# A change to a kernel

A Trainium2 kernel in raw Bass. Each change is traced through the code before it is run; then its result is given, and at the end why.

## The inputs

From the reference program:

~~~python
kernel_name = 'mk_gnn_ffn_d2_gnn_r8_99e1e2'
~~~

The reference program's inputs, by name, type and shape:

~~~text
x: float32 [1250, 512]
src: int32 [20000]
dst: int32 [20000]
L0_gnn_W: float32 [512, 1536]
L0_ffn_gate_w: float32 [512, 8]
L0_ffn_w1: float32 [8, 512, 256]
L0_ffn_w2: float32 [8, 256, 256]
L0_ffn_w3: float32 [8, 256, 512]
L0_ffn_n1: float32 [8, 256]
L0_ffn_n2: float32 [8, 256]
L1_gnn_W: float32 [512, 512]
L1_gnn_b: float32 [512]
L1_gnn_gamma: float32 [512]
L1_gnn_beta: float32 [512]
L1_ffn_w_gating: float32 [512, 6]
L1_ffn_gamma: float32 [512]
L1_ffn_w1: float32 [6, 512, 256]
L1_ffn_w2: float32 [6, 256, 512]
~~~

## The kernel

This version passes the check below. Parts that the changes do not touch are left out, as marked.

~~~python
import math
from contextlib import ExitStack
import concourse.bass as bass
from concourse import mybir
F32 = mybir.dt.float32
BF16 = mybir.dt.bfloat16
I32 = mybir.dt.int32
U32 = mybir.dt.uint32
U16 = mybir.dt.uint16
ALU = mybir.AluOpType
ACT = mybir.ActivationFunctionType
X_AXIS = mybir.AxisListType.X
N, E = 1250, 20000
P, T = 125, 10
D, C = 512, 4
HEADS, DH = 8, 64
# ... lines 17 to 29 left out
TM = 128
E0, H0, K0 = 8, 256, 2
MT0 = (K0 * N + E0 * (TM - 1)) // TM
E1, H1 = 6, 256
MT1 = (N + E1 * (TM - 1)) // TM
LANES = 3
LN_EPS, RMS_EPS, GATE_EPS = 1e-5, 1e-6, 1e-9
# ... lines 37 to 40 left out
KPIECES = ((0, 417), (417, 834), (834, N))
PAIRS = HEADS // 2
# ... lines 43 to 50 stand in the diff
def gnn_moe_kernel(nc, x, src, dst, L0_gnn_W, L0_ffn_gate_w, L0_ffn_w1, L0_ffn_w2, L0_ffn_w3,
                   L0_ffn_n1, L0_ffn_n2, L1_gnn_W, L1_gnn_b, L1_gnn_gamma, L1_gnn_beta,
# ... lines 53 to 61 stand in the diff
            return ctx.enter_context(nc.sbuf_tensor(name, shape, dt))
        def sem(name):
            return ctx.enter_context(nc.semaphore(name))
        X = sb("X", [P, T, D])
        XN = sb("XN", [P, T, D])
        XT = sb("XT", [128, C, N])
        R_W = sb("R_W", [128, 6144])
        R_B = sb("R_B", [128, 22500])
        R_A = sb("R_A", [128, 7680])
# ... lines 71 to 93 left out
        zero_rows = R_B[:, 17000:17512]
# ... lines 95 to 99 left out
        N1B = R_W[:, 0:2048]
        N2B = R_W[:, 2048:4096]
# ... lines 102 to 106 left out
        rowsA, rowsAT, hid1, norm1, norm1T = (ring(0, 512, 3), ring(1536, 512, 2), ring(2560, 256, 2),
                                              ring(3072, 256, 3), ring(3840, 256, 2))
        hid2, norm2, norm2T, madeA = ring(4352, 256, 2), ring(4864, 256, 2), ring(5376, 256, 2), ring(5888, 512, 3)
# ... lines 110 to 123 left out
        rows = [R_A[0:P, D * n:D * n + D] if n < 12 else R_B[0:P, D * (n - 12):D * (n - 12) + D]
                for n in range(K0 * T)]
        count_rows = [R_B[0:P, 14308 + N * k:14308 + N * k + N] for k in range(5)]
        ident = sb("ident", [128, 128])
# ... lines 128 to 144 left out
        mv = sb("mv", [128, T, 2])
        rstd = sb("rstd", [128, T])
        half_pow = sb("half_pow", [128, T])
        before = sb("before", [128, 128])
        ones = sb("ones", [128, 128])
        gate_w = sb("gate_w", [128, C, 8])
        logits = R_A[0:P, 6900:6980].rearrange("p (a b) -> p a b", a=10)
        top = R_A[0:P, 6980:7060].rearrange("p (a b) -> p a b", a=10)
        top_i = R_A[0:P, 7060:7140].bitcast(U32).rearrange("p (a b) -> p a b", a=10)
        pick = R_A[0:P, 7140:7160].rearrange("p (a b) -> p a b", a=10)
        iota8 = sb("iota8", [P, 8])
        iotaT = sb("iotaT", [1, MT0])
        mask = R_A[0:P, 7160:7400].rearrange("p (a b c) -> p a b c", a=3, b=10)
        place = R_A[0:128, 7400:7480].rearrange("p (a b) -> p a b", a=10)
        cnt = sb("cnt", [128, 5, 8])
        cnt_i = sb("cnt_i", [128, 8], I32)
        owner = R_B[0:1, 12288:12288 + 8 * MT0].rearrange("p (t e) -> p t e", e=8)
        owner_f = sb("owner_f", [1, MT0])
        owner_i = sb("owner_i", [1, MT0], I32)
        slot_f = sb("slot_f", [P, 2, T])
        slot = sb("slot", [P, 2, T], I32)
        gates = sb("gates", [P, 4, T])
        sq = [R_B[:, 12544 + H0 * k:12544 + H0 * k + H0] for k in range(LANES)]
        ssum = sb("ssum", [128, LANES])
        rms = sb("rms", [128, LANES])
# ... lines 170 to 176 stand in the diff
            packed_out unpacked_out ct_made ln_made ln_masked
            ct_turned ct_moved counts_out0 counts_out1
            dve_chain ln_stat ln_rstd xn_made xt_turned xt_moved
# ... lines 180 to 186 stand in the diff
            hg_stat hg_rstd hg_shift hg_gelu
            unit_rms xg_made gate1_in w1b_in w2b_in gam_in log1_made g1_step g1_exp rank1_made deg_out_made
# ... lines 189 to 191 left out
        s = {n: sem(n) for n in names.split()}
        rows_in = [sem(f"rows_in{k}") for k in range(T)]
# ... lines 194 to 199 stand in the diff
        logs_out = [s["logs_out0"], s["logs_out1"]]
        xs_in = [s["xs_in0"], s["xs_in1"], s["xs_in2"]]
        y_out = [s["y_out0"], s["y_out1"], s["y_out2"]]
        G0 = MT0 // LANES
        @block.sync
        def _(sp):
# ... lines 206 to 208 left out
            sp.dma_start(X[112:P, :, :], x_rows[112:P]).then_inc(S("x_in"), 16)
            for k in range(5):
                sp.dma_start(X[0:112, 2 * k:2 * k + 2, :], x_rows[0:112, 2 * k:2 * k + 2, :])\
                  .then_inc(count_rows_in[k], 16)
            for part, done in ((1, S("w_in")), (0, S("wq_in")), (2, S("wq_in"))):
                sp.dma_start(Wqkv[:, :, part * D:part * D + D],
                             L0_gnn_W[:, part * D:part * D + D].rearrange("(c p) n -> p c n", c=C)).then_inc(done, 16)
            def move(dest, source, done):
                for a, z in SHARES:
                    sp.dma_start(dest[a:z], source[a:z]).then_inc(done, 16)
# ... lines 219 to 228 stand in the diff
                move(logs_d[:, b * P:b * P + P].rearrange("(i p) d -> p i d", p=P), ln_stage[b % 2], logs_out[b % 2])
            def load_logs(i):
                if i > 1:
                    sp.wait_ge(S("z_made"), 6 * PAIRS * (i - 1))
                move(LNB[i % 2], logs_d[i * P:i * P + P, :], logs_in[i % 2])
            for done in logs_out:
                sp.wait_ge(done, 16 * T)
            load_logs(0)
# ... lines 237 to 264 stand in the diff
                    if wait is not None:
                        sp.wait_ge(turned, wait)
                    sp.dma_start(xs[k][:, :], slots[bass.ds(t * TM, TM), :]).then_inc(ins[k], 16)
                def store(t, k, g):
                    sp.wait_ge(moved, g * LANES + k + 1)
                    sp.dma_start(made[bass.ds(t * TM, TM), :], ys[k][:, :]).then_inc(outs[k], 16)
# ... lines 271 to 276 left out
                        store(g * LANES + k, k, g)
                if meanwhile is not None:
# ... lines 279 to 297 stand in the diff
                if t == 4:
                    load_counts()
# ... lines 300 to 303 left out
            sp.wait_ge(S("y_made"), MT0)
            sp.wait_ge(rows_in[T - 1], 16 * K0)
            move(CS_C, counts_d[2 * C * P:N, :].rearrange("(i p) d -> p i d", p=P), S("counts_in2"))
            for v, dest in ((L1_gnn_b, BIAS), (L1_gnn_gamma, GAMMA), (L1_gnn_beta, BETA)):
                sp.dma_start(dest, v.partition_broadcast(128)).then_inc(S("vec_in"), 16)
            sp.wait_ge(S("agg_made"), 1)
            for e in range(E1):
# ... lines 311 to 317 stand in the diff
            for e in range(E1):
                sp.dma_start(W2B[:, e, :].rearrange("p (c n) -> p c n", c=2),
                             L1_ffn_w2[e].rearrange("(c p) n -> p c n", c=2)).then_inc(S("w2b_in"), 16)
            sp.wait_ge(S("rows1_out"), 16 * T)
            mix_loads(slots1_d, made1_d, MT1 // LANES, xs_in, S("z_turned"), y_out, S("yy_moved"))
            for i in range(T):
# ... lines 324 to 330 stand in the diff
            pe.wait_ge(S("idx_step"), 5)
# ... lines 332 to 344 left out
            def count_tile(k, first, last):
                pe.matmul(bank(0, P, 512), oh_dst[:, k, :], oh_src[:, k, 0:512], start=first, stop=last,
                          skip_group_check=True)
# ... lines 348 to 435 left out
            def route(i, n_exp):
                for c in range(C):
                    ins = pe.matmul(bank(2, P, n_exp, 8 * i), XT[:, c, i * P:i * P + P],
                                    gate_w[:, c, 0:n_exp], start=c == 0, stop=c == C - 1,
                                    skip_group_check=True)
                return ins
            def row_turner(made0, n0, source, n_exp=0):
                def turn_row(i):
# ... lines 444 to 449 left out
                    if n_exp and i:
                        pe.wait_ge(S("xt_moved"), n0 + i)
                        route(i - 1, n_exp)
                return turn_row
            def turn_rows(made0, n0, source, n_exp=0):
                turn_row = row_turner(made0, n0, source, n_exp)
                for i in range(T):
                    turn_row(i)
            pe.wait_ge(S("ct_moved"), 3 * T)
            pe.wait_ge(S("qkv_moved"), 32)
# ... lines 460 to 467 stand in the diff
            def scores(u, thirds):
                i, j = u // PAIRS, u % PAIRS
                for t in thirds:
                    a, z = KPIECES[t]
                    g = 3 * u + t
                    for h in range(2):
                        r = DH * h
                        above_zero(pe, S("z_made"), 2 * (g - 2) + h + 1 if g > 1 else 0)
                        pe.matmul(bank(2 * h + g % 2, P, z - a), QT[r:r + DH, j, i * P:i * P + P],
                                  KT[r:r + DH, j, a:z], start=True, stop=True).then_inc(S("s_made"), 1)
            def turn_weights(u):
                for b in range(BLOCKS):
                    n = ring_at(u, b)
                    release_ring(n - 3)
                    for k in range(4):
                        h, kt = (4 * b + k) // T, (4 * b + k) % T
                        pe.wait_ge(S("p_made"), 2 * u + h + 1)
                        ins = pe.transpose(bank(4 + n % 3, P, P, k * P), SC[u % 2][h][:, kt * P:kt * P + P],
                                           ident[0:P, 0:P])
                    ins.then_inc(S("p_turned"), 1)
            def weigh_values(u):
# ... lines 489 to 494 stand in the diff
                    for h in range(2):
# ... lines 496 to 499 left out
                ins.then_inc(S("o_made"), 1)
            def turn_output(u):
                pe.wait_ge(S("ot_moved"), u + 1)
                above_zero(pe, S("x_added"), 2 * u)
                pe.transpose(bank(7, P, 128, 256), OT[u % 2], ident[:, :]).then_inc(S("ot_turned"), 1)
            scores(0, (0, 1, 2))
# ... lines 506 to 533 stand in the diff
                for c in range(n):
                    ins = pe.transpose(bank(bk, 128, rows_, c * rows_), source[:, c * 128:c * 128 + 128],
# ... lines 536 to 664 left out
        def _(act):
# ... lines 666 to 690 left out
            def move_projected(n):
                b = bank(5 + n % 3)
                act.wait_ge(S("qkv_made"), n + 1)
                if n < 24:
                    part, j, (a, z) = 1 - n // 12, n % 4, PIECES[n // 4 % 3]
                    act.activation((KT if part else QT)[:, j, a:z], b[:, 0:z - a], ACT.Copy,
                                   scale=1.0 if part else DH ** -0.5).then_inc(S("qkv_moved"), 1)
# ... lines 698 to 738 left out
            def row_mover(n0):
                def move_row(i):
                    act.wait_ge(S("xt_turned"), n0 + i + 1)
                    act.activation(XT[:, :, i * P:i * P + P],
# ... lines 743 to 752 stand in the diff
                               scale=-1.0, accum_out=den[:, 2 * (u % 2) + h:2 * (u % 2) + h + 1])\
                   .then_inc(S("p_made"), 1)
            def move_block(u, b):
                act.wait_ge(S("p_turned"), BLOCKS * u + b + 1)
                above_zero(act, S("o_made"), u - 1)
# ... lines 758 to 763 stand in the diff
                act.activation(OT[u % 2], bank(7, 128, P), ACT.Copy).then_inc(S("ot_moved"), 1)
            move_projected(32)
# ... lines 766 to 782 stand in the diff
                act.wait_ge(S("xs_turned"), t + 1)
                above_zero(act, S("h1_made"), t - 1)
                act.activation(rowsAT[t % 2], bank(t % 2), ACT.Copy).then_inc(S("xs_moved"), 1)
            def first_gelu(t):
                act.wait_ge(S("h1_made"), t + 1)
                above_zero(act, S("n1_made"), t - 1)
                act.activation(hid1[t % 2], bank(2, TM, H0), ACT.Gelu).then_inc(S("g1_made"), 1)
# ... lines 790 to 851 left out
        def _(pool):
            c = [0]
            def link(ins):
                c[0] += 1
                ins.then_inc(S("pool_chain"), 1)
                pool.wait_ge(S("pool_chain"), c[0])
# ... lines 858 to 862 left out
            link(pool.iota(tile_off[:, :], [[P, T]], base=0, channel_multiplier=0,
                           allow_small_or_imprecise_dtypes=True))
# ... lines 865 to 868 left out
            pool.iota(span_tmp[:, 0, :], [[1, 2], [2, 80]], base=0, channel_multiplier=0,
                      allow_small_or_imprecise_dtypes=True)
            pool.iota(span_tmp[:, 1, :], [[1, 2], [2, 80]], base=int(BIG), channel_multiplier=0,
# ... lines 872 to 885 stand in the diff
                link(pool.tensor_scalar(r, mv[0:P, i, 1:2], 1.0, LN_EPS, ALU.mult, ALU.add))
                if scale is None:
                    pool.tensor_tensor(r, r, half_pow[0:P, 0:1], ALU.pow).then_inc(made, 1)
                else:
                    link(pool.tensor_tensor(r, r, half_pow[0:P, 0:1], ALU.pow))
# ... lines 891 to 904 stand in the diff
            pool.tensor_tensor(inv_in[:, :], inv_in[:, :], half_pow[0:P, :], ALU.pow)
            pool.tensor_tensor(inv_out[:, :], inv_out[:, :], half_pow[0:P, :], ALU.pow).then_inc(S("degi_made"), 1)
            def inverse_rms(k, squares, n, made):
                pool.wait_ge(squares, n)
                pool.tensor_tensor(rms[:, k:k + 1], ssum[:, k:k + 1], half_pow[:, 0:1], ALU.pow).then_inc(made, 1)
# ... lines 910 to 914 left out
            for k in range(LANES):
                pool.wait_ge(y_out[k], 16 * (MT0 // LANES))
            pool.wait_ge(S("y_made"), MT0)
            for i in range(T + 4):
                if i > 3:
# ... lines 920 to 932 stand in the diff
                pool.tensor_tensor(q, q, half_pow[0:P, 0:1], ALU.pow).then_inc(S("unit_rms"), 1)
# ... lines 934 to 951 left out
        def _(dve):
            c = [0]
            def link(ins):
                c[0] += 1
                ins.then_inc(S("dve_chain"), 1)
                dve.wait_ge(S("dve_chain"), c[0])
# ... lines 958 to 996 left out
            link(dve.tensor_reduce(ctl_f[:, T:T + 1], bank(7, 1, T, 336), X_AXIS, ALU.min))
            dve.tensor_copy(ctl[:, 0:T + 1], ctl_f[:, 0:T + 1]).then_inc(S("ctl_ready"), 1)
# ... lines 999 to 1014 stand in the diff
                    dve.wait_ge(S("x_in"), 16)
                if i % 2 == 0:
                    dve.wait_ge(count_rows_in[i // 2], 16)
                c[0] += 1
                summed[i] = c[0]
                dve.bn_stats(stats[0:P, i, :], X[:, i, :]).then_inc(S("dve_chain"), 1)
            def first_moments(i):
                dve.wait_ge(S("dve_chain"), summed[i])
                dve.bn_aggr(mv[0:P, i, :], stats[0:P, i, :]).then_inc(S("ln_stat"), 1)
# ... lines 1024 to 1136 left out
            def inverse_den(u):
# ... lines 1138 to 1142 left out
                dve.scalar_tensor_tensor(rden[:, two], neg_max[:, two], -0.1 * NEG, rden[:, two],
                                         ALU.is_lt, ALU.mult).then_inc(S("rden_made"), 1)
            def add_output(u):
                i, j = u // PAIRS, u % PAIRS
                dve.wait_ge(S("ot_turned"), u + 1)
                dve.wait_ge(S("rden_made"), 2 * u + 2)
                for h in range(2):
                    xa = X[:, i, (2 * j + h) * DH:(2 * j + h) * DH + DH]
# ... lines 1151 to 1156 stand in the diff
                   .then_inc(S("deg_out_made"), 1)
            for done in counts_out:
# ... lines 1159 to 1185 stand in the diff
                link(ins)
# ... lines 1187 to 1210 stand in the diff
                for i in range(1, T):
                    link(dve.tensor_tensor(place[:, i, :], place[:, i - 1, :], tot[:, i - 1, :], ALU.add))
                link(dve.tensor_tensor(cnt[:, 0, :], place[:, T - 1, :], tot[:, T - 1, :], ALU.add))
                link(dve.tensor_scalar(cnt_i[:, :], cnt[:, 0, :], float(TM - 1), None, ALU.add))
                link(dve.tensor_scalar(cnt_i[:, :], cnt_i[:, :], 7, None, ALU.logical_shift_right))
                link(dve.tensor_copy(cnt[:, 1, :], cnt_i[:, :]))
                link(dve.memset(cnt[:, 4, :], 1.0))
                link(dve.tensor_tensor_scan(cnt[:, 2, :], cnt[:, 4, :], cnt[:, 1, :], 0.0, ALU.mult, ALU.add))
                link(dve.tensor_tensor(cnt[:, 3, :], cnt[:, 2, :], cnt[:, 1, :], ALU.subtract))
                link(dve.tensor_scalar(cnt[:, 3, :], cnt[:, 3, :], float(TM), None, ALU.mult))
                link(dve.tensor_tensor(place[0:P, :, :], place[0:P, :, :],
                                       bank(3, P, 8 * T).rearrange("p (i e) -> p i e", e=8), ALU.add))
                link(dve.tensor_tensor(place[0:P, :, :], place[0:P, :, :],
                                       cnt[0:P, 3:4, :].to_broadcast([P, T, 8]), ALU.add))
                for k, m in enumerate(masks):
                    link(dve.tensor_tensor(logits[:, :, :], m, place[0:P, :, :], ALU.mult))
                    link(dve.tensor_reduce(slot_f[:, k, :], logits[:, :, :], X_AXIS, ALU.add))
                    link(dve.tensor_copy(slot[:, k, :], slot_f[:, k, :]))
                link(dve.tensor_tensor(owner[:, 0:tiles, :], iotaT[:, 0:tiles].unsqueeze(2).to_broadcast([1, tiles, 8]),
                                       cnt[0:1, 2:3, :].to_broadcast([1, tiles, 8]), ALU.is_ge))
                link(dve.tensor_reduce(owner_f[:, 0:tiles], owner[:, 0:tiles, :], X_AXIS, ALU.add))
# ... lines 1232 to 1239 stand in the diff
                hidden_of[t] = dve.value_load(owner_i[0:1, t:t + 1], min_val=0, max_val=E0 - 1) * H0
                dve.wait_ge(S("g1_made"), t + 1)
# ... lines 1242 to 1277 left out
            def add_rows(i, n, gate, nth):
                dve.scalar_tensor_tensor(X[:, i, :], rows[n], gate, X[:, i, :],
# ... lines 1280 to 1286 stand in the diff
                dve.wait_ge(rows_in[i], 16 * K0)
                for k in range(K0):
# ... lines 1289 to 1302 left out
            def scale_shift(j):
# ... lines 1304 to 1307 left out
                dve.scalar_tensor_tensor(HG[j % 3], HG[j % 3], rstd[0:P, j:j + 1], BETA[0:P, :],
                                         ALU.mult, ALU.add).then_inc(S("hg_shift"), 1)
            def add_layer(j):
                dve.wait_ge(S("hg_gelu"), j + 1)
# ... lines 1312 to 1318 stand in the diff
                dve.wait_ge(S("unit_rms"), j + 1)
                dve.wait_ge(S("xn_made"), 2 * T + j + 1)
# ... lines 1321 to 1323 left out
                dve.scalar_tensor_tensor(XN[:, j, :], XM[j], inv_out[:, j:j + 1], GAM1[0:P, :],
                                         ALU.mult, ALU.mult).then_inc(S("xg_made"), 1)
# ... lines 1326 to 1381 left out
def kernel(**inputs):
# ... lines 1383 to 1388 left out
    for name in _INS:
        a = _np.ascontiguousarray(inputs[name])
        arrays[f"in_{name}_dram"] = a
        args.append(nc.dram_tensor(f"in_{name}_dram", a.shape, _mybir.dt.from_np(a.dtype), kind="ExternalInput").ap())
    for i, (shape, dtype) in enumerate(_OUTS):
        dt = _mybir.dt.from_np(_np.dtype(dtype))
        args.append(nc.dram_tensor(f"out_{i}_dram", shape, dt, kind="ExternalOutput").ap())
# ... lines 1396 to 1398 left out
~~~

## The check

Each version is built for the chip and then run in the instruction-level simulator with its race detector on. The run must end, and the outputs must be finite and agree with the reference within bounds. A version can fail by a data race, a semaphore race, a deadlock, NaN or inf, wrong values, a read of memory that it has not written, or a refusal by the build. The simulator fills memory that was never written with NaN and refuses most reads of bytes that still belong to an earlier tile.

## Change 1, to the kernel above

~~~diff
--- before.py
+++ after.py
@@ -43,8 +43,21 @@
 UNITS = T * PAIRS
 BLOCKS = 5
 ACT_BLOCKS, DVE_BLOCKS = (0, 1, 3), (2, 4)
+CAP = 1280
+ZEROED = E0 * CAP // TM + MT0 - K0 * N // TM
+STATS_AT, ROWS_AT, LOGITS_AT, RANKS_AT = 5, 6, 7, 8
+RING = []
+for _u in range(UNITS):
+    RING += [(_u, _b) for _b in range(BLOCKS)]
+    if _u >= ROWS_AT and (_u - ROWS_AT) % PAIRS == 0:
+        RING.append(("row", (_u - ROWS_AT) // PAIRS))
+RING.append(("row", T - 1))
+RING_AT = {entry: n for n, entry in enumerate(RING)}
 def ring_at(u, b):
-    return BLOCKS * u + b
+    return RING_AT[(u, b)]
+def tile_at(u, first):
+    i = (u - first) // PAIRS
+    return i if u >= first and (u - first) % PAIRS == 0 and i < T else None
 def above_zero(eng, sem, value):
     if not (isinstance(value, int) and value <= 0):
         eng.wait_ge(sem, value)
@@ -53,9 +66,8 @@
                    L1_ffn_w_gating, L1_ffn_gamma, L1_ffn_w1, L1_ffn_w2, out):
     counts_d = nc.dram_tensor("counts_d", (N, N), F32).ap()
     logs_d = nc.dram_tensor("logs_d", (N, N), F32).ap()
-    slots0_d = nc.dram_tensor("slots0_d", (MT0 * TM, D), F32).ap()
+    slots0_d = nc.dram_tensor("slots0_d", (ZEROED * TM, D), F32).ap()
     slots1_d = nc.dram_tensor("slots1_d", (MT1 * TM, D), F32).ap()
-    made0_d = nc.dram_tensor("made0_d", (MT0 * TM, D), F32).ap()
     made1_d = nc.dram_tensor("made1_d", (MT1 * TM, D), F32).ap()
     with ExitStack() as ctx:
         def sb(name, shape, dt=F32):
@@ -170,7 +182,11 @@
         ps = ctx.enter_context(nc.psum_tensor("ps", [128, 8 * 512], F32))
         def bank(b, rows=128, cols=512, off=0):
             return ps[0:rows, 512 * b + off:512 * b + off + cols]
-        normed = [XN[:, i, :] for i in range(T)]
+        XR = [R_A[0:P, 5000 + D * k:5000 + D * k + D] for k in range(3)]
+        counted = sb("counted", [126, 2, 8])
+        work = sb("work", [P, 2, 8])
+        base_f = sb("base_f", [1, MT0])
+        base_i = sb("base_i", [1, MT0], I32)
         names = """x_in edges_in w_in wq_in wg_in consts zero_made zeros_out
             idx_step idx_turned span_step diag_made span_sums ctl_sums ctl_ready
             win_made hot slots_free gen_win gen_hot gen_free gen_step
@@ -180,7 +196,8 @@
             qkv_made qkv_moved s_made z_made p_made p_turned pt_moved_a pt_moved_v o_made ot_moved ot_turned
             rden_made x_added x_stored
             gate_in w1e_in w2e_in w3e_in nrm_in log_made mask_made rank_made gen_fold
-            slot_made gate_step gate_exp rows_out xs_in0 xs_in1 xs_in2 xs_turned xs_moved h1_made g1_made
+            picked rank_taken count_made rows_out0 rows_out1 rows_out2
+            slot_made gate_step gate_exp xs_in0 xs_in1 xs_in2 xs_turned xs_moved h1_made g1_made
             ss_made rms_made n1_made h1_turned h1_moved h2_made g2_made ss2_made
             rms2_made h2_scaled n2_made h2_turned h2_moved y_made y_moved y_out0 y_out1 y_out2
             counts_in0 counts_in1 counts_in2 logs_out0 logs_out1 vec_in hs_made agg_made agt_moved hg_made hg_biased
@@ -194,6 +211,7 @@
         def S(n):
             return s[n]
         block = ctx.enter_context(nc.Block())
+        rows_out = [s["rows_out0"], s["rows_out1"], s["rows_out2"]]
         count_rows_in = [sem(f"count_rows_in{k}") for k in range(5)]
         logs_in = [sem("logs_in0"), sem("logs_in1")]
         counts_out = [s["counts_out0"], s["counts_out1"]]
@@ -219,10 +237,12 @@
             sp.dma_start(gate_w[:, :, :], L0_ffn_gate_w.rearrange("(c p) n -> p c n", c=C)).then_inc(S("gate_in"), 16)
             sp.wait_ge(S("zero_made"), 1)
             sp.wait_ge(S("wq_in"), 32)
-            for d, n in ((slots0_d, MT0), (slots1_d, MT1)):
-                sp.dma_start(d.rearrange("(t p) d -> p t d", p=TM),
-                             zero_rows.unsqueeze(1).to_broadcast([TM, n, D])).then_inc(S("zeros_out"), 16)
+            def zero_tiles(d, a, z):
+                sp.dma_start(d[a * TM:z * TM, :].rearrange("(t p) d -> p t d", p=TM),
+                             zero_rows.unsqueeze(1).to_broadcast([TM, z - a, D])).then_inc(S("zeros_out"), 16)
+            zero_tiles(slots1_d, 0, MT1)
             for b in range(T):
+                zero_tiles(slots0_d, 9 * b, min(9 * b + 9, ZEROED))
                 sp.wait_ge(S("ct_moved"), 3 * b + 3)
                 move(counts_d[:, b * P:b * P + P].rearrange("(i p) d -> p i d", p=P), stage[b % 2], counts_out[b % 2])
                 sp.wait_ge(S("ln_masked"), b + 1)
@@ -237,28 +257,37 @@
             load_logs(1)
             for done in counts_out:
                 sp.wait_ge(done, 16 * T)
-            sp.wait_ge(S("zeros_out"), 32)
-            for i in range(T):
-                if i > 4:
-                    sp.wait_ge(S("deg_out_made"), i - 4)
-                move(count_rows[i % 5], counts_d[i * P:i * P + P, :], count_rows_in[i % 5])
+            sp.wait_ge(S("zeros_out"), 16 * (T + 1))
+            def load_counts_of(tiles):
+                for i in tiles:
+                    if i > 4:
+                        sp.wait_ge(S("deg_out_made"), i - 4)
+                    move(count_rows[i % 5], counts_d[i * P:i * P + P, :], count_rows_in[i % 5])
+            load_counts_of(range(7))
             load_logs(2)
+            load_counts_of((7, 8))
             load_logs(3)
+            load_counts_of((9,))
+            load_logs(4)
+            load_logs(5)
             sp.wait_ge(S("deg_out_made"), T)
             for e in range(E0):
                 sp.dma_start(W3E[:, e, :].rearrange("p (c n) -> p c n", c=2),
                              L0_ffn_w3[e].rearrange("(c p) n -> p c n", c=2)).then_inc(S("w3e_in"), 16)
-            for i in range(4, T):
+            for i in range(6, T):
                 load_logs(i)
-            sp.wait_ge(S("x_added"), T * HEADS)
+            sp.wait_ge(S("s_made"), 6 * UNITS)
             for e in range(E0):
                 sp.dma_start(W1E[:, e, :].rearrange("p (c n) -> p c n", c=C),
                              L0_ffn_w1[e].rearrange("(c p) n -> p c n", c=C)).then_inc(S("w1e_in"), 16)
-            for n_, dest in ((L0_ffn_n1, N1B), (L0_ffn_n2, N2B)):
-                sp.dma_start(dest, n_.rearrange("e h -> (e h)").partition_broadcast(128)).then_inc(S("nrm_in"), 16)
+            sp.wait_ge(S("z_made"), 6 * UNITS)
             for e in range(E0):
                 sp.dma_start(W2E[:, e, :].rearrange("p (c n) -> p c n", c=2),
                              L0_ffn_w2[e].rearrange("(c p) n -> p c n", c=2)).then_inc(S("w2e_in"), 16)
+            sp.wait_ge(S("o_made"), UNITS)
+            for n_, dest in ((L0_ffn_n1, N1B), (L0_ffn_n2, N2B)):
+                sp.dma_start(dest, n_.rearrange("e h -> (e h)").partition_broadcast(128)).then_inc(S("nrm_in"), 16)
+            sp.wait_ge(S("ot_turned"), UNITS)
             sp.dma_start(WG, L1_gnn_W.rearrange("(c p) n -> p c n", c=C)).then_inc(S("wg_in"), 16)
             def mix_loads(slots, made, groups, ins, turned, outs, moved, meanwhile=None):
                 def load(t, k, wait):
@@ -279,19 +308,23 @@
                     meanwhile()
                 for k in range(LANES):
                     store((groups - 1) * LANES + k, k, groups - 1)
-            sp.wait_ge(S("log_made"), 1)
+            sp.wait_ge(S("log_made"), T)
             for done in counts_out:
                 sp.wait_ge(done, 16 * T)
             move(CS_A, counts_d[0:C * P, :].rearrange("(i p) d -> p i d", p=P), S("counts_in0"))
-            sp.wait_ge(S("rows_out"), 16 * K0 * T)
+            sp.wait_ge(S("slot_made"), 1)
+            for k in range(3):
+                sp.wait_ge(rows_out[k], 16 * K0 * len(range(k, T, 3)))
+            base = {}
             def load_counts():
                 move(CS_B, counts_d[C * P:2 * C * P, :].rearrange("(i p) d -> p i d", p=P), S("counts_in1"))
             def load_rows0(t):
                 above_zero(sp, S("xs_turned"), t - 2)
-                sp.dma_start(rowsA[t % 3], slots0_d[t * TM:t * TM + TM, :]).then_inc(xs_in[t % 3], 16)
+                base[t] = sp.value_load(base_i[0:1, t:t + 1], min_val=0, max_val=(ZEROED - 1) * TM)
+                sp.dma_start(rowsA[t % 3], slots0_d[bass.ds(base[t], TM), :]).then_inc(xs_in[t % 3], 16)
             def store_rows0(t):
                 sp.wait_ge(S("y_moved"), t + 1)
-                sp.dma_start(made0_d[t * TM:t * TM + TM, :], madeA[t % 3]).then_inc(y_out[t % 3], 16)
+                sp.dma_start(slots0_d[bass.ds(base[t], TM), :], madeA[t % 3]).then_inc(y_out[t % 3], 16)
             for t in range(MT0 + 2):
                 if t < MT0:
                     load_rows0(t)
@@ -311,7 +344,6 @@
                 sp.dma_start(W1B[:, e, :].rearrange("p (c n) -> p c n", c=C),
                              L1_ffn_w1[e].rearrange("(c p) n -> p c n", c=C)).then_inc(S("w1b_in"), 16)
             sp.dma_start(GAM1, L1_ffn_gamma.partition_broadcast(128)).then_inc(S("gam_in"), 16)
-            sp.wait_ge(S("log_made"), 1)
             sp.dma_start(gate_w[:, :, 0:E1], L1_ffn_w_gating.rearrange("(c p) n -> p c n", c=C))\
               .then_inc(S("gate1_in"), 16)
             sp.wait_ge(S("agg_made"), 3 * C)
@@ -324,7 +356,7 @@
                 sp.wait_ge(S("x_stored"), i + 1)
                 move(out[P * i:P * i + P, :], X[:, i, :], S("out_done"))
             sp.wait_ge(S("out_done"), 32 * T)
-            sp.wait_ge(S("zeros_out"), 32)
+            sp.wait_ge(S("zeros_out"), 16 * (T + 1))
         @block.tensor
         def _(pe):
             pe.wait_ge(S("consts"), 1)
@@ -460,8 +492,10 @@
             def release_ring(n):
                 if n < 0:
                     return
-                u, b = n // BLOCKS, n % BLOCKS
-                if b in ACT_BLOCKS:
+                u, b = RING[n]
+                if u == "row":
+                    pe.wait_ge(S("xt_moved"), T + b + 1)
+                elif b in ACT_BLOCKS:
                     pe.wait_ge(S("pt_moved_a"), 3 * u + ACT_BLOCKS.index(b) + 1)
                 else:
                     pe.wait_ge(S("pt_moved_v"), 2 * u + DVE_BLOCKS.index(b) + 1)
@@ -489,6 +523,10 @@
                 j = u % PAIRS
                 above_zero(pe, S("ot_moved"), u)
                 above_zero(pe, S("x_added"), 2 * u)
+                if tile_at(u + 1, LOGITS_AT) is not None:
+                    pe.wait_ge(S("picked"), tile_at(u + 1, LOGITS_AT) + 1)
+                if tile_at(u + 1, RANKS_AT) is not None:
+                    pe.wait_ge(S("rank_taken"), tile_at(u + 1, RANKS_AT) + 1)
                 for b in range(BLOCKS):
                     release_ring(ring_at(u, b))
                 for kt in range(T):
@@ -506,28 +544,51 @@
             for n in range(32, 34):
                 project(n)
             pe.wait_ge(S("qkv_moved"), 34)
-            for u in range(UNITS + 2):
+            def turn_normed_row(i):
+                n = RING_AT[("row", i)]
+                release_ring(n - 3)
+                pe.wait_ge(S("xn_made"), T + i + 1)
+                for c in range(C):
+                    ins = pe.transpose(bank(4 + n % 3, 128, P, c * P), XR[i % 3][:, c * 128:c * 128 + 128],
+                                       ident[0:P, 0:P])
+                ins.then_inc(S("xt_turned"), 1)
+            def route_tile(i):
+                if i == 0:
+                    pe.wait_ge(S("gate_in"), 16)
+                pe.wait_ge(S("xt_moved"), T + i + 1)
+                for c in range(C):
+                    ins = pe.matmul(bank(7, P, E0, 128), XT[:, c, i * P:i * P + P], gate_w[:, c, 0:E0],
+                                    start=c == 0, stop=c == C - 1, skip_group_check=True)
+                ins.then_inc(S("log_made"), 1)
+            def rank_tile(i):
+                pe.wait_ge(S("mask_made"), i + 1)
+                pe.matmul(bank(7, 126, 8, 136), before[0:126, 0:126], counted[:, i % 2, :], start=True, stop=True,
+                          skip_group_check=True).then_inc(S("rank_made"), 1)
+            for u in range(UNITS - PAIRS + RANKS_AT + 1):
                 if u + 1 < UNITS:
                     scores(u + 1, (0, 1))
-                if u >= 2:
+                if 2 <= u < UNITS + 2:
                     turn_output(u - 2)
+                if tile_at(u, LOGITS_AT) is not None:
+                    route_tile(tile_at(u, LOGITS_AT))
+                if tile_at(u, RANKS_AT) is not None:
+                    rank_tile(tile_at(u, RANKS_AT))
                 if u < UNITS:
                     turn_weights(u)
+                if tile_at(u, ROWS_AT) is not None:
+                    turn_normed_row(tile_at(u, ROWS_AT))
                 if u + 1 < UNITS:
                     scores(u + 1, (2,))
                 if 1 <= u <= UNITS:
                     weigh_values(u - 1)
-            pe.wait_ge(S("x_added"), T * HEADS)
             def rank(mask_sem, mask_v, m, made):
                 pe.wait_ge(mask_sem, mask_v)
                 pe.matmul(bank(3, P, 8 * T), before[0:P, 0:P], m, start=True, stop=True)
                 pe.matmul(bank(3, 128, 8 * T, 128), ones[0:P, :], m, start=True, stop=True,
                           skip_group_check=True).then_inc(made, 1)
-            pe.wait_ge(S("gate_in"), 16)
-            turn_rows(T, T, normed, E0)
-            pe.wait_ge(S("xt_moved"), 2 * T)
-            route(T - 1, E0).then_inc(S("log_made"), 1)
-            rank(S("mask_made"), 3, mask[:, 2, :, :].rearrange("p i e -> p (i e)"), S("rank_made"))
+            pe.wait_ge(S("rank_taken"), T)
+            pe.matmul(bank(6, 1, 8), ident[0:126, 125:126], counted[:, T % 2, :], start=True, stop=True)\
+              .then_inc(S("count_made"), 1)
             pe.wait_ge(S("slot_made"), 1)
             pe.wait_ge(S("w1e_in"), 16 * E0)
             def turn_lane(k, bk, source, n, turned, rows_=TM):
@@ -743,10 +804,6 @@
                                    bank(i % 2, 128, C * P).rearrange("p (c n) -> p c n", c=C), ACT.Copy)\
                        .then_inc(S("xt_moved"), 1)
                 return move_row
-            def move_rows(n0):
-                move_row = row_mover(n0)
-                for i in range(T):
-                    move_row(i)
             def exponential(u, h):
                 act.wait_ge(S("z_made"), 6 * u + 5 + h)
                 act.activation(SC[u % 2][h], SC[u % 2][h], ACT.Exp, bias=neg_max[:, 2 * (u % 2) + h:2 * (u % 2) + h + 1],
@@ -758,6 +815,12 @@
                 act.activation(PT[u % 2][:, 4 * b:4 * b + 4, :],
                                bank(4 + ring_at(u, b) % 3, P, 4 * P).rearrange("p (i n) -> p i n", n=P),
                                ACT.Copy).then_inc(S("pt_moved_a"), 1)
+            def move_normed_row(i):
+                n = RING_AT[("row", i)]
+                act.wait_ge(S("xt_turned"), T + i + 1)
+                act.activation(XT[:, :, i * P:i * P + P],
+                               bank(4 + n % 3, 128, C * P).rearrange("p (c n) -> p c n", c=C), ACT.Copy)\
+                   .then_inc(S("xt_moved"), 1)
             def move_output(u):
                 act.wait_ge(S("o_made"), u + 1)
                 above_zero(act, S("ot_turned"), u - 1)
@@ -766,17 +829,18 @@
             exponential(0, 0)
             exponential(0, 1)
             move_projected(33)
-            for u in range(UNITS + 1):
+            for u in range(UNITS - PAIRS + ROWS_AT + 1):
                 if u < UNITS:
                     for b in ACT_BLOCKS:
                         move_block(u, b)
+                if tile_at(u, ROWS_AT) is not None:
+                    move_normed_row(tile_at(u, ROWS_AT))
                 if u + 1 < UNITS:
                     exponential(u + 1, 0)
-                if u >= 1:
+                if 1 <= u <= UNITS:
                     move_output(u - 1)
                 if u + 1 < UNITS:
                     exponential(u + 1, 1)
-            move_rows(T)
             act.wait_ge(S("gate_step"), 1)
             act.activation(gates[:, 0, :], gates[:, 0, :], ACT.Exp).then_inc(S("gate_exp"), 1)
             def move_tile(t):
@@ -872,14 +936,14 @@
                       allow_small_or_imprecise_dtypes=True)
             link(pool.iota(spans[:, 0:2], [[P, 2]], base=0, channel_multiplier=P,
                            allow_small_or_imprecise_dtypes=True))
-            pool.affine_select(out=before[:, :], in_=ones[:, :], compare_op=ALU.is_gt, fill=0.0, base=0,
-                               pattern=[[1, 128]], channel_multiplier=-1)
+            link(pool.affine_select(out=before[:, :], in_=ones[:, :], compare_op=ALU.is_gt, fill=0.0, base=0,
+                                    pattern=[[1, 128]], channel_multiplier=-1))
+            pool.affine_select(out=before[:, :], in_=before[:, :], compare_op=ALU.not_equal, fill=1.0, base=-125,
+                               pattern=[[0, 128]], channel_multiplier=1)
+            link(pool.iota(counted[:, 0, :], [[CAP, 8]], base=0, channel_multiplier=0,
+                           allow_small_or_imprecise_dtypes=True))
             pool.affine_select(out=ident[:, :], in_=ident[:, :], compare_op=ALU.not_equal, fill=1.0, base=0,
                                pattern=[[-1, 128]], channel_multiplier=1).then_inc(S("consts"), 1)
-            def rstd_all(waited, n, eps, made):
-                pool.wait_ge(waited, n)
-                link(pool.tensor_scalar(rstd[0:P, :], mv[0:P, :, 1], 1.0, eps, ALU.mult, ALU.add))
-                pool.tensor_tensor(rstd[0:P, :], rstd[0:P, :], half_pow[0:P, :], ALU.pow).then_inc(made, 1)
             def rstd_tile(waited, n, i, scale, made):
                 r = rstd[0:P, i:i + 1]
                 pool.wait_ge(waited, n)
@@ -891,14 +955,32 @@
                     pool.tensor_tensor(r, r, scale, ALU.mult).then_inc(made, 1)
             for i in range(T):
                 rstd_tile(S("ln_stat"), i + 1, i, None, S("ln_rstd"))
-            rstd_all(S("ln_stat"), 2 * T, LN_EPS, S("ln_rstd"))
-            pool.wait_ge(S("slot_made"), 1)
-            pool.wait_ge(S("zeros_out"), 32)
-            pool.wait_ge(S("xn_made"), 2 * T)
-            for k in range(K0):
-                for i in range(T):
+            def masks_of(i):
+                pool.wait_ge(S("picked"), i + 1)
+                above_zero(pool, S("rank_taken"), i)
+                for k in range(K0):
+                    ins = pool.tensor_scalar(mask[:, k, i, :], iota8[:, :], pick[:, i, k:k + 1], None, ALU.is_equal)
+                link(ins)
+                pool.tensor_tensor(counted[0:P, i % 2, :], mask[:, 0, i, :], mask[:, 1, i, :], ALU.add)\
+                    .then_inc(S("mask_made"), 1)
+            def slots_for(i):
+                pool.wait_ge(S("rank_taken"), i + 1)
+                for k in range(K0):
+                    ins = pool.tensor_tensor(work[:, k, :], mask[:, k, i, :], counted[0:P, (i + 1) % 2, :], ALU.mult)
+                link(ins)
+                link(pool.tensor_tensor(work[:, :, 0:4], work[:, :, 0:4], work[:, :, 4:8], ALU.add))
+                link(pool.tensor_tensor(work[:, :, 0:2], work[:, :, 0:2], work[:, :, 2:4], ALU.add))
+                link(pool.tensor_tensor(slot_f[:, :, i:i + 1], work[:, :, 0:1], work[:, :, 1:2], ALU.add))
+                link(pool.tensor_copy(slot[:, :, i], slot_f[:, :, i]))
+                if i == 0:
+                    pool.wait_ge(S("zeros_out"), 16 * (T + 1))
+                for k in range(K0):
                     pool.indirect_dma_start(slots0_d, bass.IndirectOffsetOnAxis(ap=slot[:, k, i:i + 1], axis=0),
-                                            XN[:, i, :], None).then_inc(S("rows_out"), 16)
+                                            XR[i % 3], None).then_inc(rows_out[i % 3], 16)
+            for i in range(T):
+                rstd_tile(S("ln_stat"), T + i + 1, i, None, S("ln_rstd"))
+                masks_of(i)
+                slots_for(i)
             pool.wait_ge(S("deg_out_made"), T)
             link(pool.tensor_scalar(inv_in[:, :], deg_in[:, :], 1.0, None, ALU.max))
             link(pool.tensor_scalar(inv_out[:, :], deg_out[:, :], 1.0, None, ALU.max))
@@ -920,13 +1002,13 @@
                     n = i - 4
                     rstd_tile(S("ln_stat"), 2 * T + n + 1, n, inv_out[:, n:n + 1], S("ln_rstd"))
                 for k in range(K0 if i < T else 0):
-                    pool.indirect_dma_start(rows[K0 * i + k], None, made0_d,
+                    pool.indirect_dma_start(rows[K0 * i + k], None, slots0_d,
                                             bass.IndirectOffsetOnAxis(ap=slot[:, k, i:i + 1], axis=0))\
                         .then_inc(rows_in[i], 16)
             def next_norms(j):
                 rstd_tile(S("ln_stat"), 3 * T + j + 1, j, None, S("ln_rstd"))
                 r, q = rstd[0:P, j:j + 1], inv_out[:, j:j + 1]
-                pool.wait_ge(S("ln_rstd"), T + 1 + T + j + 1)
+                pool.wait_ge(S("ln_rstd"), 3 * T + j + 1)
                 link(pool.tensor_tensor(q, mv[0:P, j, 1:2], r, ALU.mult))
                 link(pool.tensor_tensor(q, q, r, ALU.mult))
                 link(pool.tensor_scalar(q, q, 1.0, LN_EPS, ALU.mult, ALU.add))
@@ -999,16 +1081,6 @@
             def row_stats(source, i):
                 link(dve.bn_stats(stats[0:P, i, :], source[:, i, :]))
                 dve.bn_aggr(mv[0:P, i, :], stats[0:P, i, :]).then_inc(S("ln_stat"), 1)
-            def layer_norm_rows(n, source, scale=None):
-                dve.wait_ge(S("ln_rstd"), n)
-                for i in range(T):
-                    if scale is None:
-                        dve.tensor_scalar(XN[:, i, :], source[:, i, :], mv[0:P, i, 0:1], rstd[0:P, i:i + 1],
-                                          ALU.subtract, ALU.mult).then_inc(S("xn_made"), 1)
-                    else:
-                        link(dve.tensor_scalar(XN[:, i, :], source[:, i, :], mv[0:P, i, 0:1], rstd[0:P, i:i + 1],
-                                               ALU.subtract, ALU.mult))
-                        scale(i)
             summed = {}
             def first_stats(i):
                 if i == 0:
@@ -1151,6 +1223,38 @@
                     dve.scalar_tensor_tensor(xa, bank(7, P, DH, 256 + h * DH),
                                              rden[:, 2 * (u % 2) + h:2 * (u % 2) + h + 1], xa,
                                              ALU.mult, ALU.add).then_inc(S("x_added"), 1)
+            def normed_row(i):
+                dve.wait_ge(S("ln_rstd"), T + i + 1)
+                above_zero(dve, rows_out[i % 3], 16 * K0 * (i // 3))
+                dve.tensor_scalar(XR[i % 3], X[:, i, :], mv[0:P, i, 0:1], rstd[0:P, i:i + 1],
+                                  ALU.subtract, ALU.mult).then_inc(S("xn_made"), 1)
+            def pick_two(i):
+                link(dve.tensor_copy(logits[:, i, :], bank(7, P, E0, 128)))
+                link(dve.max(top[:, i, :], logits[:, i, :]))
+                link(dve.max_index(top_i[:, i, :], top[:, i, :], logits[:, i, :]))
+                dve.tensor_copy(pick[:, i, :], top_i[:, i, 0:2]).then_inc(S("picked"), 1)
+            def take_ranks(i):
+                dve.tensor_copy(counted[:, (i + 1) % 2, :], bank(7, 126, 8, 136)).then_inc(S("rank_taken"), 1)
+            def take_counts():
+                dve.wait_ge(S("count_made"), 1)
+                link(dve.tensor_scalar(cnt_i[0:1, :], bank(6, 1, 8), float(TM - 1), None, ALU.add))
+                link(dve.tensor_scalar(cnt_i[0:1, :], cnt_i[0:1, :], 7, None, ALU.logical_shift_right))
+                link(dve.tensor_copy(cnt[0:1, 0, :], cnt_i[0:1, :]))
+                link(dve.scalar_tensor_tensor(cnt[0:1, 1, :], iota8[0:1, :], -float(CAP // TM), cnt[0:1, 0, :],
+                                              ALU.mult, ALU.add))
+                link(dve.memset(cnt[0:1, 4, :], 1.0))
+                link(dve.tensor_tensor_scan(cnt[0:1, 2, :], cnt[0:1, 4, :], cnt[0:1, 1, :], 0.0, ALU.mult, ALU.add))
+                link(dve.tensor_scalar(cnt[0:1, 3, :], cnt[0:1, 1, :], -float(TM), float(CAP), ALU.mult, ALU.add))
+                link(dve.tensor_tensor(owner, iotaT[:, :].unsqueeze(2).to_broadcast([1, MT0, 8]),
+                                       cnt[0:1, 2:3, :].to_broadcast([1, MT0, 8]), ALU.is_ge))
+                link(dve.tensor_reduce(owner_f[:, :], owner, X_AXIS, ALU.add))
+                link(dve.tensor_scalar(owner_f[:, :], owner_f[:, :], float(E0 - 1), None, ALU.min))
+                link(dve.tensor_copy(owner_i[:, :], owner_f[:, :]))
+                link(dve.tensor_tensor(owner, owner, cnt[0:1, 3:4, :].to_broadcast([1, MT0, 8]), ALU.mult))
+                link(dve.tensor_reduce(base_f[:, :], owner, X_AXIS, ALU.add))
+                link(dve.scalar_tensor_tensor(base_f[:, :], iotaT[:, :], float(TM), base_f[:, :], ALU.mult, ALU.add))
+                dve.tensor_copy(base_i[:, :], base_f[:, :]).then_inc(S("slot_made"), 1)
+                dve.wait_ge(S("slot_made"), 1)
             def out_degree(i):
                 dve.wait_ge(count_rows_in[i % 5], 32 * (i // 5) + 48)
                 dve.tensor_reduce(deg_out[:, i:i + 1], count_rows[i % 5], X_AXIS, ALU.add)\
@@ -1159,27 +1263,42 @@
                 dve.wait_ge(done, 16 * T)
             for t in range(3):
                 negate_scores(0, t)
-            for u in range(UNITS + 2):
+            for u in range(UNITS - PAIRS + RANKS_AT + 1):
                 if u + 1 < UNITS:
                     negate_scores(u + 1, 0)
                     negate_scores(u + 1, 1)
                 if u < UNITS:
                     move_block(u, DVE_BLOCKS[0])
-                if u >= 2:
+                if tile_at(u, LOGITS_AT) is not None:
+                    dve.wait_ge(S("log_made"), tile_at(u, LOGITS_AT) + 1)
+                if tile_at(u, RANKS_AT) is not None:
+                    dve.wait_ge(S("rank_made"), tile_at(u, RANKS_AT) + 1)
+                if 2 <= u < UNITS + 2:
                     add_output(u - 2)
+                if tile_at(u, STATS_AT) is not None:
+                    dve.wait_ge(S("x_added"), 2 * (u - 1))
+                    row_stats(X, tile_at(u, STATS_AT))
+                if tile_at(u, ROWS_AT) is not None:
+                    normed_row(tile_at(u, ROWS_AT))
+                if tile_at(u, LOGITS_AT) is not None:
+                    pick_two(tile_at(u, LOGITS_AT))
+                if tile_at(u, RANKS_AT) is not None:
+                    take_ranks(tile_at(u, RANKS_AT))
                 if u < UNITS:
                     inverse_den(u)
                 if u + 1 < UNITS:
                     negate_scores(u + 1, 2)
                 if u < UNITS:
                     move_block(u, DVE_BLOCKS[1])
-                if u < T:
-                    out_degree(u)
-                elif u % PAIRS == 2 and u >= T + PAIRS:
-                    for i in (range(u // PAIRS) if u == T + PAIRS else (u // PAIRS - 1,)):
-                        dve.wait_ge(S("x_added"), (i + 1) * HEADS)
-                        row_stats(X, i)
-            dve.wait_ge(S("x_added"), T * HEADS)
+                if u % 2 == 0 and u < 2 * T:
+                    out_degree(u // 2)
+            take_counts()
+            iota_b = iota8[:, :].unsqueeze(1).to_broadcast([P, T, 8])
+            dve.tensor_tensor(gates[:, 0, :], top[:, :, 1], top[:, :, 0], ALU.subtract).then_inc(S("gate_step"), 1)
+            dve.wait_ge(S("gate_exp"), 1)
+            link(dve.tensor_scalar(gates[:, 1, :], gates[:, 0, :], 1.0, None, ALU.add))
+            link(dve.reciprocal(gates[:, 2, :], gates[:, 1, :]))
+            link(dve.tensor_tensor(gates[:, 3, :], gates[:, 0, :], gates[:, 2, :], ALU.mult))
             def two_best():
                 for i in range(T):
                     ins = dve.max(top[:, i, :], logits[:, i, :])
@@ -1187,24 +1306,6 @@
                 for i in range(T):
                     ins = dve.max_index(top_i[:, i, :], top[:, i, :], logits[:, i, :])
                 link(ins)
-            row_stats(X, T - 1)
-            layer_norm_rows(T + 1, X)
-            dve.wait_ge(S("log_made"), 1)
-            link(dve.tensor_copy(logits[:, :, :], bank(2, P, 8 * T).rearrange("p (i e) -> p i e", e=8)))
-            two_best()
-            link(dve.tensor_copy(pick[:, :, :], top_i[:, :, 0:2]))
-            dve.tensor_tensor(gates[:, 0, :], top[:, :, 1], top[:, :, 0], ALU.subtract).then_inc(S("gate_step"), 1)
-            iota_b = iota8[:, :].unsqueeze(1).to_broadcast([P, T, 8])
-            for k in range(K0):
-                dve.tensor_tensor(mask[:, k, :, :], iota_b, pick[:, :, k:k + 1].to_broadcast([P, T, 8]),
-                                  ALU.is_equal).then_inc(S("mask_made"), 1)
-            dve.wait_ge(S("mask_made"), 2)
-            dve.tensor_tensor(mask[:, 2, :, :], mask[:, 0, :, :], mask[:, 1, :, :], ALU.add)\
-               .then_inc(S("mask_made"), 1)
-            dve.wait_ge(S("gate_exp"), 1)
-            link(dve.tensor_scalar(gates[:, 1, :], gates[:, 0, :], 1.0, None, ALU.add))
-            link(dve.reciprocal(gates[:, 2, :], gates[:, 1, :]))
-            link(dve.tensor_tensor(gates[:, 3, :], gates[:, 0, :], gates[:, 2, :], ALU.mult))
             def slots_of(masks, tiles, experts, made):
                 tot = bank(3, 128, 8 * T, 128).rearrange("p (i e) -> p i e", e=8)
                 link(dve.memset(place[:, 0, :], 0.0))
@@ -1232,8 +1333,6 @@
                 link(dve.tensor_scalar(owner_f[:, 0:tiles], owner_f[:, 0:tiles], float(experts - 1), None, ALU.min))
                 dve.tensor_copy(owner_i[:, 0:tiles], owner_f[:, 0:tiles]).then_inc(made, 1)
                 dve.wait_ge(made, 1)
-            dve.wait_ge(S("rank_made"), 1)
-            slots_of([mask[:, 0, :, :], mask[:, 1, :, :]], MT0, E0, S("slot_made"))
             dve.wait_ge(S("nrm_in"), 32)
             hidden_of = {}
             def first_squares(t):
@@ -1280,7 +1379,7 @@
                                          ALU.mult, ALU.add).then_inc(S("rows_added"), 1)
                 dve.wait_ge(S("rows_added"), nth)
             def rows_over_root(i):
-                dve.wait_ge(S("ln_rstd"), T + 1 + i + 1)
+                dve.wait_ge(S("ln_rstd"), 2 * T + i + 1)
                 dve.tensor_scalar(HS[i], X[:, i, :], mv[0:P, i, 0:1], rstd[0:P, i:i + 1],
                                   ALU.subtract, ALU.mult).then_inc(S("hs_made"), 1)
             for i in range(T):
@@ -1312,7 +1411,7 @@
                 link(dve.tensor_tensor(X[:, j, :], X[:, j, :], HG[j % 3], ALU.add))
                 row_stats(X, j)
             def unit_rows(j):
-                dve.wait_ge(S("ln_rstd"), T + 1 + T + j + 1)
+                dve.wait_ge(S("ln_rstd"), 3 * T + j + 1)
                 dve.tensor_scalar(XM[j], X[:, j, :], mv[0:P, j, 0:1], rstd[0:P, j:j + 1],
                                   ALU.subtract, ALU.mult).then_inc(S("xn_made"), 1)
             def scaled_rows(j):
~~~

### Trace

1. Hunks, in order.
- Constants: CAP 1280, ZEROED, RING with row entries, `ring_at`, `tile_at`.
- DRAM: `slots0_d` grows to ZEROED tiles, and `made0_d` goes.
- Buffers: XR (R_A 5000:6536), `counted`, `work`, `base_f`, `base_i`.
- Semaphores: `picked`, `rank_taken`, `count_made`, `rows_out0..2`.
- SP: zeroing split over the T loop, counts and logs reordered, weights gated on attention counters, dynamic row loads and stores.
- PE: bank 7 gets logits (128:136) and ranks (136:144). Row transposes join banks 4 to 6, and counts go to bank 6.
- ACT: `move_normed_row`. Pool: row 125 of `before`, per-tile masks, slots and scatters.
- DVE: stats, rows, picks and ranks inside the unit loop, then `take_counts`. `ln_rstd` thresholds are renumbered.

2. Constants. MT0 = 3516 // 128 = 27 and 2500 // 128 = 19, so ZEROED = 80 + 27 - 19 = 88. Zero slices are 0:9 up to 81:88, which cover everything. With slots1 that is 11 DMAs, or 176 = `16 * (T + 1)`. Only the full total is ever waited on, so intermediate counts mislead nobody. Pool waits for 176 before its first scatter.

3. Unit timetable. UNITS is 40; PE and DVE run u = 0..44.
- Stats fall at u = 5, 9, ..., 41. Tile 0 needs units 0..3; add_output(3) runs at u = 5, and `x_added >= 2 * (u - 1)` = 8 is exactly four units. At u = 41 the value is 80.
- Rows fall at 6..42, logits at 7..43, ranks at 8..44, ten each.
- ACT runs to u = 42, which includes row 9.

4. Ring: could a row transpose land in a bank still being read? At u = 6 the blocks are entries 30..34 and row 0 is entry 35, so `release_ring(n - 3)` checks entry 32 = (6,2), the same bank. (7,2) is entry 38 and releases the row through `xt_moved` T+1. At the end, unit 39 has entries 204..208, row 9 is 209, and it releases 206 = (39,2). ACT moves the row after its unit's blocks, in PE order. `p_turned` gets no extra increments. The DVE block mover lies in lines left out.

5. Bank 7, where several engines meet. The Trainium skill's PSUM page makes any two engines on one bank and quadrant at once a collision, so disjoint columns do not excuse overlap.
- u = 7: turn_output(5) waits `x_added` 10 and `ot_moved` 6, so the earlier DVE and ACT reads are done. route_tile(0) follows. DVE waits `log_made` 1 before add_output(5), so it does not read during the route. weigh_values(6) waits `x_added` 12 and `picked` 1.
- u = 8: rank_tile(0) comes after turn_output(6). DVE waits `rank_made` 1 before add_output(6), and weigh_values(7) waits `rank_taken` 1.
- ACT reads bank 7 only after `o_made`, hence after those DVE reads.
- u = 43: route_tile(9) depends through `xt_moved`, `xn_made`, `ln_rstd` and the stats on `x_added` 80.

6. Accumulation bits: `start` clears the whole bank in the written quadrants. Route and weigh_values each close their groups before the next matmul group begins on PE, and cleared bits leave data readable. No partial sum is open.

7. Deadlock among PE, DVE and Pool. At u = 8 PE waits `mask_made` 1 before turn_weights(8). Pool needs `picked` 1, which DVE issues in u = 7. DVE's u = 7 needs turn_weights(7), issued after route_tile(0), which needs only `gate_in` and ACT's row move from u = 6. At u = 7 `scores(8,(2,))` precedes weigh_values(6) and needs only earlier `z_made`. Pool's rstd_tile(1) needs stats at u = 9, after rank_taken 1 at u = 8. No cycle.

8. SP loads: counts 5 and 6 need `deg_out_made` 1 and 2, reached at u = 0 and 2. Logs 2 needs z 24 and is used from unit 8. Counts 7 and 8 need 3 and 4, at u = 4 and 6. Count 9 needs 5, at u = 8, and is read at u = 18. Logs 4 and 5 need z 72 and 96. `deg_out_made` T comes at u = 18, when scores through unit 19 need only logs 4. Logs 6 serves unit 24. This proceeds.

9. XR reuse. normed_row(3) waits `rows_out[0]` 32, both scatters of tile 0. Those followed `rank_taken`, hence PE's transpose of XR[0] too. Final counts are 4, 3 and 3 tiles times 32, as SP waits. Two DMAs sharing one semaphore are waited at their full sum, and later scatters cannot issue earlier.

10. Rank arithmetic. `counted[:,0]` row 125 holds 1280e. `before` row 125 is 1 and column 125 is 1 for rows 0..124, so output row p is 1280e plus earlier members, and output row 125 is the running total. take_ranks(i) puts it into the other half. masks_of(i+1) overwrites rows 0:125 of that half only after slots_for(i) read them, with links between. Row 125 of half 1 first comes from take_ranks(0), so no unwritten row is read. After ten tiles it lies in half 0 = T%2. PE waits `rank_taken` T; bank 6's last user, row 9, was moved before routing.

11. Could a slot read stale ranks across Pool cores? The operands keep their own partitions, and each dependent fold is linked. The slot copy is linked before the indirect DMA. The 8→4→2→1 fold sums one nonzero entry; 1250 < 1280, so experts cannot overlap.

12. Bases. (1280e + n + 127) >> 7 = 10e + ceil(n/128); subtracting 10e leaves the tile count. base = 128t + the sum of (1280 - 128c) over passed experts, which gives 1280E + 128(t - start). Spare tiles give 10240 + 128(t - total); total is at least 20 and t at most 26, so tile 86 of 88, within `max_val`. SP reads `base_i` after `slot_made`.

13. In-place stores: the store of tile t waits `y_moved`, which depends on its load, and bases are distinct. All scatters finished before the first load. The gathers wait `y_out`. No cross-tile overlap.

14. Removed waits. SP's later `log_made` wait before reloading `gate_w` is covered by the earlier `log_made` T. Pool's `xn_made` 2T is covered by `rank_taken`. DVE's `x_added` 80 occurs at u = 41. `ln_rstd` is now T + T + T + T, so 2T+i+1 and 3T+j+1 match.

15. Region sharing of R_A, R_W, R_B and XT during attention depends on lines left out. The gates (`s_made`, `z_made`, `o_made`, `ot_turned`) name the completion of distinct consumers, and owner starts past W1E plus W2E if those are 8192 and 4096 words. Added SBUF is about 344 bytes per partition; the total cannot be formed. Other callers of the removed helpers cannot be seen either.

16. Weighing: no fault appears in the printed lines. The riskiest access is the logits and rank writes in bank 7, closed by DVE's early `log_made` / `rank_made` waits and PE's `picked` / `rank_taken` waits. A pass is forecast, with residual doubt over hidden overlaps.

Verdict before the run: it passes the check (chance of passing: 80 in 100).

### Result

The version passed the check. It also gave the right result on a Trainium2 chip.

## Why change 1 passed

A near version deadlocked:

~~~text
DeadlockException: Deadlock detected!
simulate(): machine quiescent with 24 timeline(s) still parked — deadlock:
  core 0 I-10953: parked on SemWait { wait: SyncWait { sync_type: semaphore, id: 160, ant_name: Some("picked"), wait_mode: sem_ge_imm, wait_value: Some(1), wait_reg: None }, receive_overhead_ns: 35 }
  core 0 I-14852: parked on SemWait { wait: SyncWait { sync_type: semaphore, id: 250, ant_name: Some("logs_in0"), wait_mode: sem_ge_imm, wait_value: Some(64), wait_reg: None }, receive_overhead_ns: 11 }
[cut]
~~~

From that version to this one (the hunks that bear on the fault; 3 others are left out):

~~~diff
--- before.py
+++ after.py
@@ -260,15 +259,21 @@
                 sp.wait_ge(done, 16 * T)
             sp.wait_ge(S("zeros_out"), 16 * (T + 1))
-            for i in range(T):
-                if i > 4:
-                    sp.wait_ge(S("deg_out_made"), i - 4)
-                move(count_rows[i % 5], counts_d[i * P:i * P + P, :], count_rows_in[i % 5])
+            def load_counts_of(tiles):
+                for i in tiles:
+                    if i > 4:
+                        sp.wait_ge(S("deg_out_made"), i - 4)
+                    move(count_rows[i % 5], counts_d[i * P:i * P + P, :], count_rows_in[i % 5])
+            load_counts_of(range(7))
             load_logs(2)
+            load_counts_of((7, 8))
             load_logs(3)
+            load_counts_of((9,))
+            load_logs(4)
+            load_logs(5)
             sp.wait_ge(S("deg_out_made"), T)
             for e in range(E0):
                 sp.dma_start(W3E[:, e, :].rearrange("p (c n) -> p c n", c=2),
                              L0_ffn_w3[e].rearrange("(c p) n -> p c n", c=2)).then_inc(S("w3e_in"), 16)
-            for i in range(4, T):
+            for i in range(6, T):
                 load_logs(i)
             sp.wait_ge(S("s_made"), 6 * UNITS)
~~~

The easiest place to break was the order of SP's queue. `load_counts_of(range(7))` followed by `load_logs(2)` keeps it right. Counts 5 and 6 need `deg_out_made` 1 and 2, which `out_degree(u // 2)` gives at u = 0 and 2. Logs 2 then waits only for `z_made` 24.

The near version put all ten counts first. Count 9 needs `deg_out_made` 5, given at u = 8. At u = 7 DVE calls `negate_scores(8, ...)`, and unit 8 is row tile 2, so it needs logs 2, still queued behind count 9. The printed message agrees: `logs_in0` at 64 is the second fill of that buffer at 32 a move, tile 2. The other parked wait, `picked` at 1, follows, because `pick_two(0)` comes later in DVE's u = 7; the waiter is likely Pool in `masks_of(0)`. The DVE wait itself stands in lines left out.

`load_logs(4)` before the `deg_out_made` T wait matters likewise (not run alone): unit 16 needs it at u = 15, while T comes at u = 18.

The deciding rule is from the code: SP issues in order, so a wait there holds every later load.

The trace in hindsight. The forecast was right. Step 8 decided it: its counter values (1 and 2; 3 and 4; 5; z 24, 72, 96) recount correctly, and it compares the `deg_out_made` T wait with the logs needed then. Step 7's "No cycle" covers PE, DVE and Pool only; SP is closed by step 8.

Step 15 rested on left-out lines and a condition: "W1E plus W2E if those are 8192 and 4096 words". The printed lines fit it: W1E is 8 × 4 × 256 = 8192 words, and since `hid2` and `norm2` are 256 wide, W2E is 8 × 2 × 256 = 4096, which together give the 12288 where `owner` starts. Where the two lie in R_B stands in lines left out. Its 344 bytes are right: 64 + 64 + 108 + 108.

The simulator's pass settles the overlap doubts for the checked run, and the chip gave the right result. Step 16 names bank 7 as riskiest; the near version broke in SP's queue.

To carry over. When work on one engine is spread over later loop trips, recheck each in-order DMA queue that waits on its counter: for every load behind such a wait, compare the trip that raises the counter with the trip that first needs the load.
